# A change to a kernel

A Trainium2 kernel in Tile. Each change is traced through the code before it is run; then its result is given, and at the end why.

## The inputs

From the reference program:

~~~python
kernel_name = 'mk_prb_d1_jaxref_r8_bfec6f'
_drawn_inputs = setup_inputs
def setup_inputs(seed: int=0):
    np.random.seed(seed)
    _w = jnp.asarray
    def _L0_attn_setup():
        import jax, jax.numpy as jnp
        import numpy as np
        HEAD_NUM = 16
        NEG_BIG = 1000000.0
        key = jax.random.key(seed)
        ks = jax.random.split(key, 5)
        E = 128
        B, S = (1, 512)
        x = jax.random.normal(ks[0], (B, S, E), dtype=jnp.float32)
        W1 = jax.random.normal(ks[1], (E, 3 * E), dtype=jnp.float32) * (1.0 / np.sqrt(E))
        b1 = jax.random.normal(ks[2], (3 * E,), dtype=jnp.float32) * 0.02
        Wp = jax.random.normal(ks[3], (E, E), dtype=jnp.float32) * (1.0 / np.sqrt(E))
        bp = jax.random.normal(ks[4], (E,), dtype=jnp.float32) * 0.02
        return {'x': x, 'W1': W1, 'b1': b1, 'Wp': Wp, 'bp': bp}
    _L0_attn_in = _L0_attn_setup()
    def _L0_ffn_setup():
        import jax, jax.numpy as jnp
        import numpy as np
        TOP_K = 2
        def _ffn(x, gw, uw, dw):
            return jax.nn.silu(x @ gw.T) * (x @ uw.T) @ dw.T
        key = jax.random.key(seed)
        ks = jax.random.split(key, 8)
        w = lambda k, shape: jax.random.normal(k, shape, jnp.float32) * 0.02
        return dict(x=jax.random.normal(ks[0], (4, 256, 128), jnp.float32), gate_w=w(ks[1], (8, 128)), expert_gate=w(ks[2], (8, 352, 128)), expert_up=w(ks[3], (8, 352, 128)), expert_down=w(ks[4], (8, 128, 352)), shared_gate=w(ks[5], (352, 128)), shared_up=w(ks[6], (352, 128)), shared_down=w(ks[7], (128, 352)))
    _L0_ffn_in = _L0_ffn_setup()
    _d = {'L0_attn_x': _L0_attn_in['x'], 'L0_attn_W1': _L0_attn_in['W1'], 'L0_attn_b1': _L0_attn_in['b1'], 'L0_attn_Wp': _L0_attn_in['Wp'], 'L0_attn_bp': _L0_attn_in['bp'], 'L0_ffn_gate_w': _L0_ffn_in['gate_w'], 'L0_ffn_expert_gate': _L0_ffn_in['expert_gate'], 'L0_ffn_expert_up': _L0_ffn_in['expert_up'], 'L0_ffn_expert_down': _L0_ffn_in['expert_down'], 'L0_ffn_shared_gate': _L0_ffn_in['shared_gate'], 'L0_ffn_shared_up': _L0_ffn_in['shared_up'], 'L0_ffn_shared_down': _L0_ffn_in['shared_down']}
    _x0 = _d['L0_attn_x']
    _d['L0_attn_x'] = jax.random.normal(jax.random.fold_in(jax.random.key(seed), 1), (8, 512, 128), dtype=_x0.dtype)
    del _x0
    return _d
def setup_inputs(seed=0):
    import zlib
    import numpy as np
    out = dict(_drawn_inputs(seed))
    spreads = {}
    factors = {'L0_attn_b1': 17.328,
     'L0_attn_bp': 15.961,
     'L0_ffn_gate_w': 8.0,
     'L0_ffn_expert_gate': 8.0,
     'L0_ffn_expert_up': 8.0,
     'L0_ffn_expert_down': 8.0,
     'L0_ffn_shared_gate': 5.959,
     'L0_ffn_shared_up': 5.908,
     'L0_ffn_shared_down': 5.937}
    for name, (base, spread) in spreads.items():
        noise = np.random.default_rng([zlib.crc32(name.encode()), seed]).standard_normal(out[name].shape)
        drawn = base * np.exp(spread * noise) if base else spread * noise
        out[name] = jnp.asarray(drawn.astype(out[name].dtype))
    for name, factor in factors.items():
        out[name] = (out[name] * factor).astype(out[name].dtype)
    return out
~~~

## The kernel

This version passes the check below.

~~~python
import struct
from contextlib import ExitStack
from functools import partial
import concourse.bass as bass
import concourse.tile as tile
from concourse import mybir
from concourse.bass import ds, ts
from concourse.masks import make_identity
from concourse._compat import with_exitstack
F32 = mybir.dt.float32
I32 = mybir.dt.int32
BF16 = mybir.dt.bfloat16
AF = mybir.ActivationFunctionType
ALU = mybir.AluOpType
AX = mybir.AxisListType
PSUM = bass.MemoryType.PSUM
PE = mybir.EngineType.PE
SP = mybir.EngineType.SP
DVE = mybir.EngineType.DVE
ACT = mybir.EngineType.Activation
DRAM = bass.MemoryType.DRAM
SYNC = mybir.DependencyInfo(mybir.DependencyClass.Sync, mybir.DependencyReason.DATA)
P = 128
B, S, E = 8, 512, 128
H, D = 16, 8
NC = S // P
NT = B * NC
NG = H // 4
HH = H // 2
NU = 3
NV = 2
AHEAD = 8
EARLY = 9
NE = 8
FF = 352
NF = 3
FP = NF * P
TOPK = 2
NP = TOPK * NT * P
BLK = P
MB = 2
PAIR = MB * BLK
NB = (NP // BLK + NE - 1 + MB - 1) // MB * MB
LAG = 3
EPS = 1e-5
MASKED = -1e30
PAIR_OF_ONES = struct.unpack("<f", b"\x80\x3f\x80\x3f")[0]
QK = 9 * D
@with_exitstack
def attn_moe_kernel(
    ctx: ExitStack,
    tc: tile.TileContext,
    x: bass.AP,
    w1q: bass.AP,
    w1k: bass.AP,
    bq: bass.AP,
    bk: bass.AP,
    w1v: bass.AP,
    bv: bass.AP,
    wp: bass.AP,
    bp: bass.AP,
    gate_w: bass.AP,
    w_exp: bass.AP,
    out: bass.AP,
):
    nc = tc.nc
    const = ctx.enter_context(tc.tile_pool(name="const", bufs=1))
    ctx.enter_context(tc.manual_schedule(engines={PE, DVE, ACT, SP}))
    eps_sb = const.tile([P, 1], F32, name="eps_sb")
    nc.vector.memset(eps_sb, EPS)
    x_sb = const.tile([P, NT, E], F32, name="x_sb")
    w1q_sb = const.tile([E, P], F32, name="w1q_sb")
    w1k_sb = const.tile([E, P], F32, name="w1k_sb")
    bq_sb = const.tile([P, 1], F32, name="bq_sb")
    bk_sb = const.tile([P, 1], F32, name="bk_sb")
    w1v_sb = const.tile([E, H * D], F32, name="w1v_sb")
    bv_sb = const.tile([P, H, D], F32, name="bv_sb")
    gate_sb = const.tile([E, NE], F32, name="gate_sb")
    ws_sb = const.tile([P, 3 * FP], F32, name="ws_sb")
    wp_sb = const.tile([E, E], F32, name="wp_sb")
    bp_sb = const.tile([P, E], F32, name="bp_sb")
    def load_x(b):
        nc.sync.dma_start(x_sb[:, ts(b, NC), :], x[b].rearrange("(c p) e -> p c e", p=P))
    root = const.tile([P, 1], F32, name="root")
    nc.scalar.activation(root, eps_sb, AF.Sqrt)
    load_x(0)
    nc.sync.dma_start(w1q_sb, w1q)
    nc.sync.dma_start(w1k_sb, w1k)
    nc.scalar.dma_start(gate_sb, gate_w)
    nc.scalar.dma_start(bq_sb, bq)
    nc.scalar.dma_start(bk_sb, bk)
    nc.scalar.dma_start(w1v_sb, w1v)
    load_x(1)
    nc.sync.dma_start(bv_sb.rearrange("p h d -> p (h d)"), bv.to_broadcast([P, H * D]))
    for b in range(2, B):
        load_x(b)
    nc.sync.dma_start(ws_sb, w_exp[NE])
    ident = const.tile([P, P], F32, name="ident")
    make_identity(nc, ident)
    v_ext = []
    for i in range(NV):
        t = const.tile([P, NC, H, 32], F32, name=f"v_ext{i}")
        v_ext.append(t)
    qs, ks = [], []
    for i in range(NU):
        q = const.tile([P, HH, S], BF16, name=f"qs{i}")
        k = const.tile([P, HH, S], BF16, name=f"ks{i}")
        qs.append(q)
        ks.append(k)
    nc.gpsimd.memset(ks[0][64:96].rearrange("p h s -> p (h s)").bitcast(F32), PAIR_OF_ONES)
    for t in v_ext:
        nc.gpsimd.memset(t, 0.0)
        nc.gpsimd.memset(t[:, :, :, D : D + 1], 1.0)
    mask_q = const.tile([P, P], BF16, name="mask_q")
    mask_k = const.tile([P, P], BF16, name="mask_k")
    for m, sign in ((mask_q, 1), (mask_k, -1)):
        nc.gpsimd.memset(m, 0.0)
        nc.gpsimd.affine_select(
            out=m, in_=m, pattern=[[-sign, P]], compare_op=ALU.is_ge, fill=MASKED,
            base=0, channel_multiplier=sign,
        )
    ident16 = const.tile([P, P], BF16, name="ident16")
    nc.scalar.copy(ident16, ident)
    ones16 = const.tile([P, P], BF16, name="ones16")
    nc.gpsimd.memset(ones16, 1.0)
    before = const.tile([P, P], BF16, name="before")
    nc.gpsimd.affine_select(
        out=before, in_=ones16, pattern=[[1, P]], compare_op=ALU.is_gt, fill=0.0,
        base=0, channel_multiplier=-1,
    )
    count_i = const.tile([P, NB], I32, name="count_i")
    nc.gpsimd.iota(count_i, pattern=[[1, NB]], base=0, channel_multiplier=0)
    rank = const.tile([P, NE], F32, name="rank")
    for e in range(NE):
        nc.vector.memset(rank[:, e : e + 1], float(NE - e))
    upto = const.tile([P, NE, NE], F32, name="upto")
    nc.gpsimd.memset(upto, 1.0)
    nc.gpsimd.affine_select(
        out=upto, in_=upto, pattern=[[1, NE], [-1, NE]], compare_op=ALU.is_ge, fill=0.0,
        base=0, channel_multiplier=0,
    )
    xnT = const.tile([E, NT * P], F32, name="xnT")
    rows_attT = const.tile([P, NT * P], F32, name="rows_attT")
    rows = rows_attT.rearrange("p (t e) -> p t e", e=E)
    attT = rows_attT
    weight = const.tile([P, TOPK, NT], F32, name="weight")
    slot = const.tile([P, TOPK, NT], I32, name="slot")
    expert = const.tile([P, NB], I32, name="expert")
    dram1 = ctx.enter_context(tc.tile_pool(name="dram1", bufs=1, space=DRAM))
    slots = dram1.tile([NB * BLK, E], F32, name="slots")
    results = dram1.tile([NB * BLK, E], F32, name="results")
    def pool(name, bufs, **kw):
        return ctx.enter_context(tc.tile_pool(name=name, bufs=bufs, **kw))
    dram = pool("scratch", 2, space=DRAM)
    qk = pool("qk", 1)
    at = pool("at", 2)
    pr = pool("prob", 4)
    hid = pool("hid", 2)
    res = pool("res", 3)
    w_ps = pool("w_ps", 1, space=PSUM)
    m_ps = pool("m_ps", 1, space=PSUM)
    av_ps = pool("av_ps", 1, space=PSUM)
    gu_ps = pool("gu_ps", 1, space=PSUM)
    mi_ps = pool("mi_ps", 2, space=PSUM)
    def misc(shape, name, dtype=F32):
        return mi_ps.tile(shape, dtype, tag="mi", name=name)
    a_sb, in_dram, parts_of = {}, {}, {}
    def project_qk(b, i):
        if i == 0:
            p_new = qk.tile([P, 2, 3, S], BF16, name="parts")
            r_new = qk.tile([P, 2, S], F32, name="rest")
            parts_of[b] = p_new, r_new
        parts, rest = parts_of[b]
        w, bias = ((w1q_sb, bq_sb), (w1k_sb, bk_sb))[i]
        ps = misc([P, S], "qk_ps")
        nc.tensor.matmul(ps, lhsT=w, rhs=xnT[:, ts(b, S)], start=True, stop=True)
        nc.scalar.activation(parts[:, i, 0, :], ps, AF.Identity, bias=bias)
        nc.vector.scalar_tensor_tensor(
            rest[:, i, :], ps, bias, parts[:, i, 0, :], ALU.add, ALU.subtract
        )
    def split_qk(b, i):
        parts, rest = parts_of[b]
        nc.scalar.copy(parts[:, i, 1, :], rest[:, i, :])
        nc.vector.tensor_tensor(parts[:, i, 2, :], rest[:, i, :], parts[:, i, 1, :], ALU.subtract)
        if i == 0:
            dq = dram.tile([3, D * H, S], BF16, name="dq")
            nc.sync.dma_start(dq.rearrange("p m s -> m p s"), parts[:, 0])
            in_dram[b] = (dq.rearrange("p (d h) s -> (p d) h s", h=H),)
        else:
            dk = dram.tile([5, D * H, S], BF16, name="dk")
            nc.sync.dma_start(dk[:3].rearrange("p m s -> m p s"), parts[:, 1])
            nc.sync.dma_start(dk[3:].rearrange("p m s -> m p s"), parts[:, 1, :2])
            in_dram[b] += (dk.rearrange("p (d h) s -> (p d) h s", h=H),)
    def project_v(b):
        ps = misc([P, NC, H, D], "v_ps")
        for c in range(NC):
            nc.tensor.matmul(
                ps[:, c].rearrange("p h d -> p (h d)"),
                lhsT=xnT[:, ts(b * NC + c, P)], rhs=w1v_sb, start=True, stop=True,
            )
        nc.vector.tensor_tensor(
            v_ext[b % NV][:, :, :, :D], ps,
            bv_sb.unsqueeze(1).to_broadcast([P, NC, H, D]), ALU.add,
        )
    def fetch(u):
        b, half = divmod(u, 2)
        heads = ds(half * HH, HH)
        rows_q, rows_k = in_dram[b]
        for r in range(3):
            at_ = slice(24 * r, 24 * r + 24)
            nc.sync.dma_start(qs[u % NU][at_], rows_q[:, heads])
            d = nc.sync.dma_start(ks[u % NU][at_], rows_k[8 * r : 8 * r + 24, heads])
        return d.ins
    def scores(out_, n, jj, i, queries):
        u, h = n // 2 % NU, n % 2 * 4 + jj
        q, k = qs[u][:, h, :], ks[u][:, h, :]
        if queries:
            lhsT, rhs = q[:QK, ts(i, P)], k[:QK, : (i + 1) * P]
        else:
            lhsT, rhs = k[: QK + 3, ts(i, P)], q[: QK + 3, i * P :]
        nc.tensor.matmul(out_, lhsT=lhsT, rhs=rhs, start=True, stop=False)
    def masked(out_, m):
        nc.tensor.matmul(out_, lhsT=ident16, rhs=m, start=False, stop=True)
    TILES = [("wide", 0), ("wide", 2), ("mixed", 0), ("mixed", 2), ("half", 0)]
    NTILES = len(TILES)
    def fill(n, kind, j, queries):
        ps = (m_ps if queries else w_ps).tile([P, 2, S], F32, name="sc" if queries else "scT")
        m = mask_q if queries else mask_k
        by_width = {(i + 1) * P if queries else S - i * P: i for i in range(NC)}
        def diagonal(w):
            return w - P if queries else 0
        for t in range(2):
            if kind == "half":
                for u in range(2):
                    scores(ps[:, t, ts(u, 2 * P)], n, 2 * t + u, by_width[2 * P], queries)
                    at_ = u * 2 * P + diagonal(2 * P)
                    masked(ps[:, t, at_ : at_ + P], m)
                continue
            at_ = 0
            for w in (S,) if kind == "wide" else (3 * P, P):
                scores(ps[:, t, at_ : at_ + w], n, j + t, by_width[w], queries)
                d = at_ + diagonal(w)
                masked(ps[:, t, d : d + P], m)
                at_ += w
        return ps
    row_max = {}
    def maxima(n, kind, j):
        ps = fill(n, kind, j, True)
        if (kind, j) == TILES[0]:
            m_new = at.tile([P, 4, NC], F32, name="row_max")
            row_max[n] = m_new
        m = row_max[n]
        if kind == "wide":
            found = [(ps, m[:, j : j + 2, 3])]
        elif kind == "mixed":
            found = [
                (ps[:, :, : 3 * P], m[:, j : j + 2, 2]),
                (ps[:, :, 3 * P :], m[:, j : j + 2, 0]),
            ]
        else:
            found = [(ps.rearrange("p t (u k) -> p (t u) k", u=2), m[:, :, 1])]
        for x_, out_ in found:
            nc.vector.tensor_reduce(out_, x_, AX.X, ALU.max)
    def shift_parts(n):
        m = row_max.pop(n).rearrange("p j c -> p (j c)")
        parts = at.tile([P, 3, 16], BF16, name="m_parts")
        rest = at.tile([P, 16], F32, name="m_rest")
        nc.vector.scalar_tensor_tensor(parts[:, 0], m, -2.0, m, ALU.mult, ALU.add)
        nc.vector.scalar_tensor_tensor(rest, m, -1.0, parts[:, 0], ALU.mult, ALU.subtract)
        nc.vector.scalar_tensor_tensor(parts[:, 1], rest, 2.0, rest, ALU.mult, ALU.subtract)
        nc.vector.tensor_tensor(parts[:, 2], rest, parts[:, 1], ALU.subtract)
        return parts
    def shift(n, parts):
        ps = misc([48, P], "mT_ps", BF16)
        nc.tensor.transpose(ps, parts.rearrange("p r m -> p (r m)"), ident16)
        mT = at.tile([48, P], BF16, name="mT")
        nc.vector.tensor_copy(mT, ps)
        for r in range(3):
            nc.sync.dma_start(
                qs[n // 2 % NU][QK + r : QK + r + 1, ts(n % 2, 4), :].rearrange(
                    "o h (c s) -> o (h c) s", s=P
                ),
                mT[ts(r, 16)],
            )
    def weigh(n, kind, j):
        ps = fill(n, kind, j, False)
        pT = pr.tile([P, 2, S], F32, name="pT")
        nc.scalar.activation(pT, ps, AF.Exp, scale=D**-0.5)
        return pT
    def attend(n, tiles, av):
        b, g = divmod(n, NG)
        def add(jj, c, weights):
            nc.tensor.matmul(
                av[32 * jj : 32 * jj + 32, c * P :], lhsT=v_ext[b % NV][:, c, 4 * g + jj, :],
                rhs=weights, start=(c == 0), stop=(c == NC - 1), skip_group_check=True,
            )
        heads = [(j + t, pT[:, t]) for _, j, pT in reversed(tiles) for t in range(2)]
        kind = tiles[0][0]
        if kind == "wide":
            for jj, w in heads:
                add(jj, 0, w)
        elif kind == "mixed":
            for jj, w in heads:
                add(jj, 1, w[:, : 3 * P])
            for jj, w in heads:
                add(jj, 3, w[:, 3 * P :])
        else:
            for t, w in heads:
                for u in range(2):
                    add(2 * t + u, 2, w[:, ts(u, 2 * P)])
    group_sums = {}
    def evacuate(n, av):
        o_sb = at.tile([P, S], F32, name="o_sb")
        nc.scalar.copy(o_sb, av)
        group_sums[n] = o_sb
    def divide(n):
        b, g = divmod(n, NG)
        o_sb = group_sums.pop(n)
        ot = misc([P, NC, 4, 32], "ot")
        for c in range(NC):
            nc.tensor.transpose(ot[:, c].rearrange("p j s -> p (j s)"), o_sb[:, ts(c, P)], ident)
        rden = at.tile([P, NC, 4, 1], F32, name="rden")
        nc.vector.reciprocal(rden, ot[:, :, :, D : D + 1])
        if g == 0:
            a_new = at.tile([P, NC, E], F32, name="a_new")
            a_sb[b] = a_new
        nc.vector.tensor_tensor(
            a_sb[b][:, :, ts(g, 4 * D)].rearrange("p c (j d) -> p c j d", d=D),
            ot[:, :, :, :D], rden.to_broadcast([P, NC, 4, D]), ALU.mult,
        )
    def turn(b):
        ps = misc([E, S], "aT_ps")
        for c in range(NC):
            nc.tensor.transpose(ps[:, ts(c, P)], a_sb[b][:, c, :], ident)
        nc.scalar.copy(attT[:, ts(b, S)], ps)
    def offset(b):
        xb = x_sb[:, ts(b, NC), :]
        with tc.issue_after(sent[-1]):
            nc.gpsimd.tensor_tensor(xb, xb, bp_sb.unsqueeze(1).to_broadcast([P, NC, E]), ALU.add)
    def join(b):
        ps = misc([P, NC, E], "p_ps")
        for c in range(NC):
            nc.tensor.matmul(
                ps[:, c], lhsT=attT[:, ts(b * NC + c, P)], rhs=wp_sb, start=True, stop=True
            )
        xb = x_sb[:, ts(b, NC), :]
        nc.vector.tensor_tensor(xb, ps, xb, ALU.add)
    stream = [("shared", j) for j in range(EARLY)]
    stream += [("routed", j) for j in range(NB // MB)]
    stream += [("shared", j) for j in range(EARLY, NT // MB)]
    weights, held, turned, hidden = {}, {}, {}, {}
    later_pools = {}
    sent, stored = [], []
    def load_weights(k, c):
        if k >= len(stream) or stream[k][0] == "shared":
            return
        j = MB * stream[k][1] + c
        e = nc.sync.value_load(expert[0:1, j : j + 1], min_val=0, max_val=NE - 1)
        w = later_pools["wexp"].tile([P, 3 * FP], F32, name="w")
        nc.sync.dma_start(w, w_exp[ds(e, 1)].rearrange("o p f -> p (o f)"))
        weights.setdefault(k, []).append(w)
    def load_slots(k):
        if k >= len(stream) or stream[k][0] == "shared":
            return
        j = stream[k][1]
        s = later_pools["inp"].tile([P, MB, E], F32, name="s")
        d = nc.sync.dma_start(s, slots[ts(j, PAIR)].rearrange("(c p) e -> p c e", p=P))
        for i in sent:
            tc.add_manual_dep(d.ins, i.name, SYNC, reason="any pair may be in this block")
        held[k] = s
    def turn_slots(k):
        kind, j = stream[k]
        if kind == "shared":
            turned[k] = [ws_sb], xnT[:, ts(j, PAIR)]
            return
        s = held.pop(k)
        ps = misc([E, PAIR], "s_ps")
        for c in range(MB):
            nc.tensor.transpose(ps[:, ts(c, P)], s[:, c, :], ident)
        sT = later_pools["inp"].tile([E, PAIR], F32, name="sT")
        nc.scalar.copy(sT, ps)
        turned[k] = weights[k], sT
    def chunk(k, f):
        w, sT = turned[k]
        if f == 0:
            h_new = hid.tile([P, NF, PAIR], F32, name="h")
            hidden[k] = h_new
        h = hidden[k]
        gu = gu_ps.tile([P, 2, PAIR], F32, name="gu")
        for i in range(2):
            for c in range(len(w)):
                part = ts(c, PAIR // len(w))
                nc.tensor.matmul(
                    gu[:, i, part], lhsT=w[c][:, ds(i * FP + f * P, P)], rhs=sT[:, part],
                    start=True, stop=True,
                )
        th = res.tile([P, PAIR], F32, name="th")
        nc.scalar.activation(th, gu[:, 0], AF.Tanh, scale=0.5)
        nc.vector.scalar_tensor_tensor(th, th, 1.0, gu[:, 0], ALU.add, ALU.mult)
        nc.vector.tensor_tensor(h[:, f], gu[:, 1], th, ALU.mult)
    def down(k):
        kind, j = stream[k]
        w, _ = turned.pop(k)
        h = hidden.pop(k)
        y = misc([P, MB, E], "y")
        for c in range(MB):
            for f in range(NF):
                nc.tensor.matmul(
                    y[:, c], lhsT=h[:, f, ts(c, P)],
                    rhs=w[c % len(w)][:, ds(2 * FP + f * P, P)],
                    start=(f == 0), stop=(f == NF - 1),
                )
        if kind == "routed":
            o = res.tile([P, MB, E], F32, name="o")
            nc.scalar.copy(o, y)
            nc.scalar.dma_start(results[ts(j, PAIR)].rearrange("(c p) e -> p c e", p=P), o)
            stored.append(j)
            return
        xb = x_sb[:, ts(j, MB), :]
        nc.vector.scalar_tensor_tensor(xb, y, 0.5, xb, ALU.mult, ALU.add)
    def experts():
        turn_slots(0)
        for k in range(len(stream)):
            yield partial(chunk, k, 0), [partial(down, k - 1)] if k else []
            for c in range(MB):
                load_weights(k + 2, c)
            if k + 1 == EARLY:
                load_slots(k + 1)
            if k >= EARLY:
                load_slots(k + 2)
            yield partial(chunk, k, 1), [partial(turn_slots, k + 1)] if k + 1 < len(stream) else []
            if k + 1 == EARLY:
                load_slots(k + 2)
            yield partial(chunk, k, 2), []
        yield None, [partial(down, len(stream) - 1)]
    def send(i, t):
        d = nc.gpsimd.indirect_dma_start(
            slots, bass.IndirectOffsetOnAxis(ap=slot[:, i, t : t + 1], axis=0), rows[:, t, :], None,
        )
        if sent:
            tc.declare_no_dep(d.ins, group="sends", reason="no two pairs share a slot")
        tc.add_to_no_dep_group("sends", d.ins)
        sent.append(d.ins)
    got = {}
    def collect(t, i):
        r = later_pools["got"].tile([P, E], F32, name="r")
        nc.gpsimd.indirect_dma_start(
            r, None, results, bass.IndirectOffsetOnAxis(ap=slot[:, i, t : t + 1], axis=0)
        )
        got[t, i] = r
    def add_up(t, i):
        nc.vector.scalar_tensor_tensor(
            x_sb[:, t, :], got.pop((t, i)), weight[:, i, t : t + 1], x_sb[:, t, :],
            ALU.mult, ALU.add,
        )
    beside = experts()
    aside = []
    late = []
    total_steps = B * NG * NTILES
    ready = {}
    def due(step, f):
        ready.setdefault(step, []).append(f)
    def look(t):
        n, i = divmod(t, NTILES)
        maxima(n, *TILES[i])
        if i == NTILES - 1:
            parts = shift_parts(n)
            due(t - AHEAD + 1, partial(shift, n, parts))
    def side(step, most):
        for f in ready.pop(step, []):
            f()
        for _ in range(most):
            if aside:
                aside.pop(0)()
    def extra():
        do, more = next(beside, (None, []))
        if do is not None:
            do()
        aside.extend(more)
    early = ExitStack()
    ro = early.enter_context(tc.tile_pool(name="router", bufs=1))
    ln = early.enter_context(tc.tile_pool(name="ln", bufs=3))
    count = ro.tile([P, NB], F32, name="count")
    nc.gpsimd.tensor_copy(count, count_i)
    logits = ro.tile([P, NT, NE], F32, name="logits")
    zeros = ro.tile([P, 1, E], F32, name="zeros")
    nc.gpsimd.memset(zeros, 0.0)
    none = ro.tile([P, NT, NE], BF16, name="none")
    nc.vector.memset(none, 0.0)
    mv = ro.tile([P, NT, 2], F32, name="mv")
    rstd = ro.tile([P, NT], F32, name="rstd")
    less = ro.tile([P, NT], F32, name="less")
    def clear(behind):
        step = 12
        for at_ in range(0, NB, step):
            d = nc.gpsimd.dma_start(
                slots[at_ * P : (at_ + step) * P].rearrange("(c p) e -> p c e", p=P),
                zeros.to_broadcast([P, step, E]),
            )
            tc.add_manual_dep(d.ins, behind.name, SYNC, reason="the queues are theirs till then")
    def measure(t0, t1):
        for t in range(t0, t1):
            stats = ln.tile([P, 6], F32, name="stats")
            nc.vector.bn_stats(stats, x_sb[:, t, :])
            nc.vector.bn_aggr(mv[:, t, :], stats)
    def scale(b0, b1):
        these = slice(b0 * NC, b1 * NC)
        std = ln.tile([P, (b1 - b0) * NC], F32, name=f"std{b0}", bufs=1)
        nc.scalar.activation(std, mv[:, these, 1], AF.Sqrt, bias=eps_sb)
        nc.vector.reciprocal(rstd[:, these], std)
        nc.vector.scalar_tensor_tensor(
            less[:, these], mv[:, these, 0], -1.0, rstd[:, these], ALU.mult, ALU.mult
        )
    def norm(b):
        tp = misc([E, S], "tp")
        for c in range(NC):
            t = b * NC + c
            if c % 2:
                nc.scalar.activation(
                    rows[:, t, :], x_sb[:, t, :], AF.Identity,
                    bias=less[:, t : t + 1], scale=rstd[:, t : t + 1],
                )
            else:
                nc.vector.scalar_tensor_tensor(
                    rows[:, t, :], x_sb[:, t, :], rstd[:, t : t + 1],
                    less[:, t : t + 1].to_broadcast([P, E]), ALU.mult, ALU.add,
                )
            nc.tensor.transpose(tp[:, ts(c, P)], rows[:, t, :], ident)
        nc.scalar.copy(xnT[:, ts(b, S)], tp)
    def gate(b):
        lg = misc([P, NC, NE], "lg")
        for c in range(NC):
            nc.tensor.matmul(
                lg[:, c, :], lhsT=xnT[:, ts(b * NC + c, P)], rhs=gate_sb, start=True, stop=True
            )
        nc.scalar.copy(logits[:, ts(b, NC), :], lg)
    def spread(v):
        return v.unsqueeze(2).to_broadcast([P, NT, NE])
    def route():
        rank_b = rank.unsqueeze(1).to_broadcast([P, NT, NE])
        lmax = ro.tile([P, NT], F32, name="lmax")
        nc.vector.tensor_reduce(lmax, logits, AX.X, ALU.max)
        left = logits
        hots, tops = [], [lmax]
        for i in range(TOPK):
            if i:
                rest = ro.tile([P, NT, NE], F32, name="rest")
                nc.vector.scalar_tensor_tensor(rest, hots[0], MASKED, logits, ALU.mult, ALU.add)
                left = rest
                top = ro.tile([P, NT], F32, name=f"top{i}")
                nc.vector.tensor_reduce(top, left, AX.X, ALU.max)
                tops.append(top)
                yield
            cand = ro.tile([P, NT, NE], F32, name=f"cand{i}")
            nc.vector.tensor_tensor(cand, left, spread(tops[i]), ALU.is_equal)
            nc.vector.tensor_tensor(cand, cand, rank_b, ALU.mult)
            if not i:
                yield
            first = ro.tile([P, NT], F32, name=f"first{i}")
            nc.vector.tensor_reduce(first, cand, AX.X, ALU.max)
            hot = ro.tile([P, NT, NE], F32, name=f"hot{i}")
            nc.vector.tensor_tensor(hot, cand, spread(first), ALU.is_equal)
            hots.append(hot)
        both = ro.tile([P, NT, NE], BF16, name="both")
        nc.vector.tensor_tensor(both, hots[0], hots[1], ALU.add)
        yield
        mine = ro.tile([P, NE], F32, name="mine")
        nc.vector.tensor_reduce(mine, both.rearrange("p t e -> p e t"), AX.X, ALU.add)
        mine16 = ro.tile([P, NE], BF16, name="mine16")
        nc.vector.tensor_copy(mine16, mine)
        place = misc([P, NT, NE], "place")
        nc.tensor.matmul(place, lhsT=before, rhs=none, start=True, stop=False)
        for t in range(NT - 1):
            nc.tensor.matmul(
                place[:, t + 1 :], lhsT=ones16,
                rhs=both[:, t : t + 1].to_broadcast([P, NT - 1 - t, NE]),
                start=False, stop=False, skip_group_check=True,
            )
        nc.tensor.matmul(place, lhsT=before, rhs=both, start=False, stop=True)
        total_ps = misc([P, NE], "total_ps")
        nc.tensor.matmul(total_ps, lhsT=ones16, rhs=mine16, start=True, stop=True)
        total = ro.tile([P, NE], F32, name="total")
        nc.vector.tensor_copy(total, total_ps)
        most = NT * P // BLK
        full_at = ro.tile([P, most], F32, name="full_at")
        nc.vector.tensor_scalar_mul(full_at, count[:, :most], float(BLK))
        over = ro.tile([P, NE, most], F32, name="over")
        nc.vector.tensor_tensor(
            over, total.unsqueeze(2).to_broadcast([P, NE, most]),
            full_at.unsqueeze(1).to_broadcast([P, NE, most]), ALU.is_gt,
        )
        blocks = ro.tile([P, NE], F32, name="blocks")
        nc.vector.tensor_reduce(blocks, over, AX.X, ALU.add)
        sums = ro.tile([P, NE, NE], F32, name="sums")
        nc.vector.tensor_tensor(
            sums, upto, blocks.unsqueeze(1).to_broadcast([P, NE, NE]), ALU.mult
        )
        ends = ro.tile([P, NE], F32, name="ends")
        nc.vector.tensor_reduce(ends, sums, AX.X, ALU.add)
        starts = ro.tile([P, NE], F32, name="starts")
        nc.vector.tensor_tensor(starts, ends, blocks, ALU.subtract)
        where = ro.tile([P, NT, NE], F32, name="where")
        nc.vector.scalar_tensor_tensor(
            where, starts.unsqueeze(1).to_broadcast([P, NT, NE]), float(BLK), place,
            ALU.mult, ALU.add,
        )
        yield
        for i in range(TOPK):
            own = ro.tile([P, NT, NE], F32, name=f"own{i}")
            nc.vector.tensor_tensor(own, where, hots[i], ALU.mult)
            own_sum = ro.tile([P, NT], F32, name=f"own_sum{i}")
            nc.vector.tensor_reduce(own_sum, own, AX.X, ALU.add)
            nc.vector.tensor_copy(slot[:, i], own_sum)
        for i in range(TOPK):
            for t in range(NT):
                send(i, t)
        yield
        done = ro.tile([P, NB, NE], F32, name="done")
        nc.vector.tensor_tensor(
            done, count.unsqueeze(2).to_broadcast([P, NB, NE]),
            ends.unsqueeze(1).to_broadcast([P, NB, NE]), ALU.is_ge,
        )
        which = ro.tile([P, NB], F32, name="which")
        nc.vector.tensor_reduce(which, done, AX.X, ALU.add)
        nc.vector.tensor_scalar_min(expert, which, float(NE - 1))
        yield
        prob = ro.tile([P, NT, NE], F32, name="prob")
        nc.vector.tensor_tensor(prob, logits, spread(lmax), ALU.subtract)
        nc.scalar.activation(prob, prob, AF.Exp)
        psum = ro.tile([P, NT], F32, name="psum")
        nc.vector.tensor_reduce(psum, prob, AX.X, ALU.add)
        nc.vector.reciprocal(psum, psum)
        chosen = []
        for i in range(TOPK):
            p_ = ro.tile([P, NT], F32, name=f"p{i}")
            nc.vector.tensor_tensor(p_, tops[i], lmax, ALU.subtract)
            nc.scalar.activation(p_, p_, AF.Exp)
            nc.vector.tensor_tensor(p_, p_, psum, ALU.mult)
            chosen.append(p_)
        wsum = ro.tile([P, NT], F32, name="wsum")
        nc.vector.scalar_tensor_tensor(
            wsum, chosen[0], 1e-20, chosen[1], ALU.add, ALU.add
        )
        nc.vector.reciprocal(wsum, wsum)
        for i in range(TOPK):
            nc.vector.scalar_tensor_tensor(
                weight[:, i], chosen[i], 0.5, wsum, ALU.mult, ALU.mult
            )
    routing = route()
    done_routing = []
    def some_routing():
        if not done_routing and next(routing, "end") == "end":
            done_routing.append(True)
            early.close()
            later_pools["wexp"] = pool("wexp", 3 * MB)
            later_pools["inp"] = pool("inp", 3)
            later_pools["got"] = pool("got", 10)
    measure(0, NC)
    scale(0, 1)
    norm(0)
    measure(NC, 3 * NC)
    project_qk(0, 0)
    measure(3 * NC, 3 * NC + 2)
    split_qk(0, 0)
    project_qk(0, 1)
    measure(3 * NC + 2, 4 * NC)
    split_qk(0, 1)
    behind = fetch(0)
    scale(1, 4)
    for i in range(1, NU):
        nc.sync.dma_start(ks[i][QK : QK + 3], ks[0][QK : QK + 3])
    fetch(1)
    clear(behind)
    project_v(0)
    gate(0)
    norm(1)
    measure(4 * NC, NT)
    scale(4, B)
    gate(1)
    norm(2)
    gate(2)
    nc.sync.dma_start(wp_sb, wp)
    nc.sync.dma_start(bp_sb, bp.to_broadcast([P, E]))
    whole = 3
    gathers = [(t, i) for t in range(NT) for i in range(TOPK)]
    spare = total_steps + whole - NF * len(stream)
    alone = {total_steps - 2 - 2 * i for i in range(spare)}
    for t in range(AHEAD):
        look(t)
        if t < AHEAD - whole:
            norm(t + 3)
            gate(t + 3)
        else:
            extra()
            some_routing()
        side(t - AHEAD, 1)
    for n in range(B * NG):
        b, g = divmod(n, NG)
        waiting = []
        if g == 0 and b + 1 < B:
            due(5 * n + 3, partial(project_qk, b + 1, 0))
            due(5 * n + 4, partial(split_qk, b + 1, 0))
            due(5 * n + 4, partial(project_qk, b + 1, 1))
            due(5 * n + 5, partial(split_qk, b + 1, 1))
            due(5 * n + 5, partial(project_v, b + 1))
        if g == 2:
            due(5 * n + 2, partial(offset, b))
        for i, (kind, j) in enumerate(TILES):
            step = n * NTILES + i
            if i == 3 and n % 2 == 1 and (n + 3) // 2 < 2 * B:
                fetch((n + 3) // 2)
            waiting.append((kind, j, weigh(n, kind, j)))
            if step not in alone:
                extra()
            if step + AHEAD < total_steps:
                look(step + AHEAD)
            some_routing()
            for f in late:
                f()
            late = []
            if i == 1:
                av = av_ps.tile([P, S], F32, name="av")
            if i in (1, 3, 4):
                late = [partial(attend, n, waiting, av)]
                waiting = []
            side(step, 1)
            if len(stored) == NB // MB:
                for _ in range(2 + step % 2):
                    if gathers:
                        collect(*gathers[0])
                        due(step + LAG, partial(add_up, *gathers.pop(0)))
        late.append(partial(evacuate, n, av))
        due(step + 2, partial(divide, n))
        if g == NG - 1:
            due(step + 3, partial(turn, b))
            due(step + 4, partial(join, b))
    for f in late:
        f()
    while aside or beside is not None:
        do, more = next(beside, (None, []))
        if do is None and not more and not aside:
            break
        if do is not None:
            do()
        aside.extend(more)
        while aside:
            aside.pop(0)()
    for step in sorted(ready):
        for f in ready[step]:
            f()
    while gathers:
        collect(*gathers[0])
        add_up(*gathers.pop(0))
    for b in range(B):
        nc.sync.dma_start(out[b].rearrange("(c p) e -> p c e", p=P), x_sb[:, ts(b, NC), :])
_OUT = (B, S, E)
def _lay_out(inp):
    import numpy as np
    a = {k: np.asarray(v) for k, v in inp.items()}
    w1 = a["L0_attn_W1"].reshape(E, H, 3 * D)
    b1 = a["L0_attn_b1"].reshape(H, 3 * D)
    def by_dim(v):
        return np.swapaxes(v, -1, -2).reshape(*v.shape[:-2], D * H)
    def experts(name):
        return np.concatenate([a[f"L0_ffn_expert_{name}"], a[f"L0_ffn_shared_{name}"][None]], axis=0)
    pad = ((0, 0), (0, 0), (0, FP - FF))
    w_gate = np.pad(experts("gate").transpose(0, 2, 1), pad)
    w_up = np.pad(experts("up").transpose(0, 2, 1), pad)
    w_down = np.pad(experts("down"), pad)
    w_down = w_down.reshape(NE + 1, E, NF, P).transpose(0, 3, 2, 1).reshape(NE + 1, P, FP)
    arrays = {
        "x": a["L0_attn_x"],
        "w1q": by_dim(w1[:, :, :D]),
        "w1k": by_dim(w1[:, :, D : 2 * D]),
        "bq": by_dim(b1[:, :D]).reshape(P, 1),
        "bk": by_dim(b1[:, D : 2 * D]).reshape(P, 1),
        "w1v": w1[:, :, 2 * D :].reshape(E, H * D),
        "bv": b1[:, 2 * D :].reshape(1, H * D),
        "wp": a["L0_attn_Wp"],
        "bp": a["L0_attn_bp"].reshape(1, E),
        "gate_w": a["L0_ffn_gate_w"].T,
        "w_exp": np.concatenate([w_gate, w_up, w_down], axis=2),
    }
    return {f"in_{k}_dram": np.ascontiguousarray(v) for k, v in arrays.items()}
def kernel(**inputs):
    import concourse.bacc as bacc
    from concourse.bass_utils import run_bass_kernel_spmd
    nc = bacc.Bacc("TRN2", target_bir_lowering=False, num_devices=1)
    arrays = _lay_out(inputs)
    args = [
        nc.dram_tensor(k, v.shape, mybir.dt.from_np(v.dtype), kind="ExternalInput").ap()
        for k, v in arrays.items()
    ]
    args.append(nc.dram_tensor("out_0_dram", _OUT, F32, kind="ExternalOutput").ap())
    with tile.TileContext(nc) as tc:
        attn_moe_kernel(tc, *args)
    r = run_bass_kernel_spmd(nc, [arrays], core_ids=[0])
    return r.results[0]["out_0_dram"]
~~~

## The check

Each version is built for the chip and then run in the instruction-level simulator with its race detector on. The run must end, and the outputs must be finite and agree with the reference within bounds. A version can fail by a data race, a semaphore race, a deadlock, NaN or inf, wrong values, a read of memory that it has not written, or a refusal by the build. The simulator fills memory that was never written with NaN and refuses most reads of bytes that still belong to an earlier tile. Tile gives a tile its slot at its first write; tiles of one tag take their slots in the order in which the code first writes them, while other ready work may be reordered; a deadlock over slots is found when the kernel is built.

## Change 1, to the kernel above

~~~diff
--- before.py
+++ after.py
@@ -30,7 +30,7 @@
 NU = 3
 NV = 2
 AHEAD = 8
-EARLY = 9
+EARLY = 10
 NE = 8
 FF = 352
 NF = 3
@@ -579,6 +579,7 @@
         nc.tensor.matmul(place, lhsT=before, rhs=both, start=False, stop=True)
         total_ps = misc([P, NE], "total_ps")
         nc.tensor.matmul(total_ps, lhsT=ones16, rhs=mine16, start=True, stop=True)
+        yield
         total = ro.tile([P, NE], F32, name="total")
         nc.vector.tensor_copy(total, total_ps)
         most = NT * P // BLK
~~~

### Trace

1. The diff, hunk by hunk.
 - `EARLY = 9` becomes 10. This changes the order of `stream` and the two `k + 1 == EARLY` prefetches, plus `k >= EARLY`. Buffers: `wexp`, `inp`, `slots`, `expert`, `results`.
 - A `yield` is added in `route()` after the `total_ps` matmul and before `nc.vector.tensor_copy(total, total_ps)`. It touches pool `mi_ps`, tag "mi", bufs 2, where `place` and `total_ps` are live across it. Every later part of `route()` moves one call later.

2. EARLY, length of the stream. NP = 2·32·128 = 8192, so NP/128 = 64; NB = (64+7+1)//2·2 = 72. Routed entries: 36; shared: 16; total 52 for either value. `spare = 160 + 3 - 156 = 7`, unchanged. Shared j still covers 0..9 and 10..15, each once. This closes.

3. EARLY, prefetches. At k=8, `load_weights(10, c)` is the first routed load. At k=9 (k+1 == 10) `load_slots(10)` runs, then `load_slots(11)` after chunk 1; k=9 is below EARLY, so neither is loaded twice. At k=10, `load_slots(12)` follows. At k=9, `turn_slots(10)` goes into `aside` after `load_slots(10)`, so `held.pop(10)` finds it. The `inp` pool's `s` has 3 bufs, with at most 10, 11 and 12 outstanding. This closes.

4. EARLY against the routing. Do the `later_pools` exist at k=8? Extra calls begin at t=5, three of them before step 0, so the second call for k=8 (index 25) falls on step 22. `route()` ends around step 5 even with one more yield. The first `offset` is due at step 12, while `sent` fills at step 2. Both close by the program order.

5. EARLY at the tail. The last routed `down(45)` is queued at extra index 3·46 = 138, step 135, so `stored` reaches 36 soon after. Collections begin there, and `while gathers:` takes any remainder. This closes.

6. The yield: which call reaches it? Calls of `some_routing()` come at t=5, 6, 7 and then each step. Call 1 ends at `if not i: yield`. Call 2 ends after `tops.append(top)`. Call 3 ends after `both`. Call 4, at step 0, writes `place` and `total_ps` and now stops at the new yield. Call 5, at step 1, copies `total` and computes `where`, the last reader of `place`.
 Before the change call 4 also ran through `where`, so both readers were issued before any later "mi" tile.

7. Does anything take a "mi" tile between calls 4 and 5? Extras: t=5 runs chunk(0,0) with no follower; t=6 runs chunk(0,1) and queues `turn_slots(1)`, which `side(-2, 1)` pops (shared, no PSUM tile); t=7 runs chunk(0,2). Step 0 runs chunk(1,0) and queues `down(0)`. Then `look(8)`, call 4, and `side(0, 1)`. `ready` has nothing for step 0: shift(0) was due at -3, the next at 2. `aside.pop(0)()` therefore runs `down(0)`: `y = misc([P, MB, E], "y")`.

8. Who holds the two slots then? `place` has its reader in `where`, and `total_ps` its reader in `tensor_copy(total, total_ps)`; both are issued in call 5 of step 1. So PE's first write of `y` waits for one of those two VectorE reads.

9. Can VectorE reach them? `down(0)` is shared, so it ends in `nc.vector.scalar_tensor_tensor(xb, y, 0.5, xb, ALU.mult, ALU.add)`, a VectorE read of `y` issued at step 0. Next come step 1's chunk(1,1) and `look(9)` operations, and only then the copy of `total`. `tc.manual_schedule(engines={PE, DVE, ACT, SP})` names DVE and PE, so these streams keep the written order; the Trainium skill also gives the engine's own queue as strict FIFO. The cycle is: `y` matmul waits for a slot; the slot waits for the `total` copy (or `where`); that copy stands behind the VectorE read of `y`; that read waits for the `y` matmul.

10. Could a third slot break it? `mi_ps = pool("mi_ps", 2, space=PSUM)` gives two, and PSUM is full: w_ps 2 + m_ps 2 + av_ps 1 + gu_ps 1 + mi_ps 2 = 8 banks. Could `total_ps` be free early? Its sole reader is the moved copy. Reordering would be the only escape, and the manual schedule over DVE takes it away.

11. Weighing: the EARLY change closes everywhere. The new yield leaves both "mi" slots held by tiles whose readers sit behind the read of `y` on VectorE. This follows from the written order alone and does not depend on data or timing. The forecast is a deadlock over slots, found when the kernel is built, before any value is computed.

Verdict before the run: it deadlocks (chance of passing: 3 in 100).

### Result

The version deadlocked.

~~~text
DeadlockException: Deadlock detected!
Tile y_671 (needed by I-672, InstMatmult from kernel.py::408) is waiting for a slot of tag 'mi' of pool 'mi_ps' (bufs=2); all of that tag's slots are held by place_635, total_ps_669.
If the tiles on a line above must be live at the same time, raise bufs= for their tag or give some of them another tag.
  line 796, in kernel: with tile.TileContext(nc) as tc:
~~~

## Trying a fix

Steps 8 and 9 found this fault: `y_671` is the tile of `down(0)`, and the holders `place_635` and `total_ps_669` fill tag `mi` (bufs=2) across the added `yield`. The repair must pause where neither is live, so the `yield` belongs before `place`.

~~~diff
--- before.py
+++ after.py
@@ -569,4 +569,5 @@
         mine16 = ro.tile([P, NE], BF16, name="mine16")
         nc.vector.tensor_copy(mine16, mine)
+        yield
         place = misc([P, NT, NE], "place")
         nc.tensor.matmul(place, lhsT=before, rhs=none, start=True, stop=False)
@@ -580,5 +581,4 @@
         total_ps = misc([P, NE], "total_ps")
         nc.tensor.matmul(total_ps, lhsT=ones16, rhs=mine16, start=True, stop=True)
-        yield
         total = ro.tile([P, NE], F32, name="total")
         nc.vector.tensor_copy(total, total_ps)
~~~

Call 4 now writes only `mine` and `mine16`, which lie in `ro`. `down(0)` can take and read `y` before call 5 at step 1 writes `place` and `total_ps` and issues their readers through `where`. Sends move to step 2, still ahead of the first `offset` at step 12 and the first routed load at step 22. `EARLY = 10` stays. The remaining risk is an ordering fault from the later `EARLY` that the first deadlock hid; it looks small. Chance of passing: 92 in 100.

The patched version passed the check.

The run confirms that the deadlock is gone with `EARLY = 10` and a fourth-call pause kept, and it shows no ordering fault hidden behind it; neither hunk was tested alone, and the patched version was not run on a chip. The patch cures the fault. It gives up the pause between the matmul into `total_ps` and its copy. A `yield` just after that copy would also leave one slot free for `y`, so "must pause where neither is live" is stricter than the rule; that placement was not run.

## Why change 1 failed

The rule follows from the message and the code's `bufs`: tiles of a tag that must be live together cannot exceed its slots. It bites when the reads that would free a slot are ordered behind, or need, work that waits for the next tile. Here the next tile's own reader stands ahead of the freeing reads on VectorE. A second link runs through TensorE: the VectorE work of `chunk(1, 1)`, also ahead of them, needs matmuls that the code writes after the one into `y`. That VectorE link is inferred from the code and `tc.manual_schedule`, not printed by the message. In the passing kernel both tiles had their readers in the same call, before `down(0)`.

On a chip. The build stops while the instructions are being ordered, so no program exists and nothing reaches a chip.

The trace in hindsight. The forecast was right. Steps 6 to 9 decided it.

Step 4 is loose where it says "`route()` ends around step 5": with seven yields the eighth call ends it, at step 4. Its conclusion stands.

`EARLY = 10`, closed in steps 2 to 5, stands in the patched version, which passed, so it was not enough to cause the failure.

To carry over. When a `yield` is added inside a generator that shares a PSUM tag with other work, count the tiles still unread at that point, and check whether the caller takes more tiles of the tag than there are free slots before the generator resumes. If it does, check whether the freeing reads stand behind, or need, anything that waits for such a tile, such as its reader on the same in-order engine.
